# A change to a kernel

A Trainium2 kernel in raw Bass. Each change is traced through the code before it is run; then its result is given, and at the end why.

## The inputs

From the reference program:

~~~python
kernel_name = 'mk_prb_d2_jaxref_r4_85ad11'
~~~

The reference program's inputs, by name, type and shape:

~~~text
L0_attn_encodings: float32 [8, 1024, 256]
L0_attn_attn_W: float32 [256, 768]
L0_attn_attn_b: float32 [768]
L0_attn_out_W: float32 [256, 256]
L0_attn_out_b: float32 [256]
L0_ffn_router_w: float32 [256, 8]
L0_ffn_router_b: float32 [8]
L0_ffn_expert_w: float32 [8, 256, 256]
L0_ffn_expert_b: float32 [8, 256]
L1_attn_W1: float32 [512, 256]
L1_attn_b1: float32 [512]
L1_attn_W2: float32 [256, 512]
L1_attn_b2: float32 [256]
L1_attn_Wq: float32 [256, 256]
L1_attn_Wk: float32 [256, 256]
L1_attn_Wv: float32 [256, 256]
L1_attn_Wo: float32 [256, 256]
L1_ffn_W_exp: float32 [256, 1024]
L1_ffn_b_exp: float32 [1024]
L1_ffn_up_weights: float32 [10, 512, 2, 2]
L1_ffn_up_bias: float32 [1024]
L1_ffn_down_weights: float32 [10, 512, 2, 2]
L1_ffn_W_con: float32 [1024, 256]
L1_ffn_b_con: float32 [256]
L1_ffn_down_bias: float32 [256]
~~~

## The kernel

This version passes the check below. Parts that the changes do not touch are left out, as marked.

~~~python
from contextlib import ExitStack
import numpy as np
import concourse.bass as bass
from concourse import mybir
F32 = mybir.dt.float32
BF16 = mybir.dt.bfloat16
ALU = mybir.AluOpType
ACT = mybir.ActivationFunctionType
AX = mybir.AxisListType.X
P = 128
NB, T, D = 8, 1024, 256
H, HS = 16, 16
QH = 4
NQ = H // QH
TT = T // P
KC = D // P
NE = 8
FH = 1024
HT = FH // P
MH = 2 * D
MT = MH // P
STAGES = 10
HALF = 512
QUARTER = 256
BLK = HS
Q_ORDER = (0, 0, 1, 0, 2, 1)
K_ORDER = (0, 1, 0, 2, 0, 1)
SROWS = BLK * len(Q_ORDER)
MROWS = 3
SCALE = HS ** -0.5
NEG = -1.0e30
BIG = 3.0e38
VC = HS + 1
LN_EPS = 1e-5
EPS = 1e-6
BLOCKS = [(0, 0), (0, 1)]
# ... lines 37 to 39 left out
NBL = len(BLOCKS)
NP_ = NBL * NQ
SLOTS = 3
NTILE = T // P + NE - 1
L0_BLOCKS = [i for i, (which, _) in enumerate(BLOCKS) if which == 0]
N_BANK = 7
HOLD = {"score": 2, "max": 4, "fill": 3}
def layer_of(bi):
    return BLOCKS[bi][0]
def layer(n):
    return BLOCKS[n // NQ][0]
def key_tiles(n, hq):
    return 4 if layer(n) == 0 and hq == 0 else TT
def first_col(n, hq, kt):
    return max(0, kt * P - hq * HALF) if layer(n) == 0 else 0
def diagonal(n, hq, kt):
    return layer(n) == 0 and kt * P >= hq * HALF
def max_width(n, t, half):
    return HALF if layer(n) == 1 else min(HALF, (t + 1) * P - half * HALF)
def max_diagonal(n, t, half):
    return layer(n) == 0 and half == t // 4
FILLS = ("ln_turn", "hy_turn", "values", "router", "qk", "heads", "max_turn", "o_turn",
         "o_proj", "rank", "tile_turn", "expert", "met1", "met2", "ffn1", "ffn2", "fold", "fold_bias", "up_turn")
ON_PE = FILLS + ("score", "product", "max")
PIECES = {"values": 2, "qk": 2, "o_proj": 2, "met1": 2, "met2": 4, "ffn1": 2, "ffn2": 8}
def qk_stages(n):
    out = []
    for half in range(2):
        out += [("qk", (n, half)), ("qk_rest", (n, half))]
    return out + [("stack", (n,))]
def four(kind, bi):
    return [(kind, (bi, t)) for t in range(4)]
def norm_a(bi):
    return four("ln_stats", bi) + [("ln_var", (bi,)), ("ln_rstd", (bi,))]
def norm_b(bi):
    out = four("ln_apply", bi) + four("ln_turn", bi)
    out.append(("ln_bias", (bi,)))
    if layer_of(bi) == 0:
        return out
    return (out + four("hy_clip", bi) + four("hy_square", bi)
            + [(kind, (bi,)) for kind in ("hy_a", "hy_b", "hy_c", "hy_d")] + four("hy_scale", bi) + four("hy_turn", bi))
def router_stages(bi):
    return [(kind, (bi,)) for kind in ("router", "route_a", "route_b", "route_c", "rank", "rank_a", "rank_b", "scatter")]
def expert_stages(bi, lo, hi):
    return [(kind, (bi, j)) for j in range(lo, hi) for kind in ("tile_in", "tile_turn", "expert", "tile_out")]
def combine_stages(bi):
    return [(kind, (bi, t)) for t in range(4) for kind in ("gather", "combine")]
def metric_stages(bi):
    out = []
    for half in range(2):
        out += [("met1", (bi, half, mt)) for mt in range(MT)] + [("met2", (bi, half, pair)) for pair in range(2)]
    return out
def ffn_stages(bi, quarter):
    return [("ffn1", (bi, quarter, hp)) for hp in range(4)] + [("gelu", (bi, quarter)), ("ffn2", (bi, quarter))]
def finish_stages(bi):
    out = []
    for t in range(4):
        out += [("o_turn", (bi, t)), ("o_proj", (bi, t))]
        if layer_of(bi) == 1:
            out += [("o_x0", (bi, t)), ("o_add", (bi, t))]
        out.append(("store", (bi, t)))
    return out
def second_stages(n):
    out, heads = [], None
# ... lines 104 to 118 left out
def first_stages(n):
    out = [("max_init", (n,))] if layer(n) == 0 else []
    return out + [("max", (n, j, t, half)) for j in range(QH) for t in range(TT) for half in range(2)
                  if max_width(n, t, half) > 0]
LOW, HIGH = 7, STAGES - 7
UP, DOWN = 0, 1
FLY_AT = [HT * (2 ** (k + 1) - 2) for k in range(LOW + 1)]
def up_stages():
    out = [("bcon", ()), ("fly", (UP,)), ("fold_bias", ()), ("high_bias", ())] + [("fold", (UP, b2)) for b2 in range(4)]
    out += [("high", (UP, st, g)) for st in range(HIGH) for g in range(2)]
    return out + [("up_turn", (hp,)) for hp in range(4)] + [("bm1", ())]
def down_stages():
    out = [("down_load", ())] + [("high", (DOWN, st, g)) for st in range(HIGH) for g in range(2)]
    return out + [("fly", (DOWN,))] + [("fold", (DOWN, b2)) for b2 in range(4)]
def width_of(kind, args):
    if kind == "score":
        return (HALF - first_col(*args[:3])) / HALF
    if kind == "product":
        return (HALF - first_col(*args)) / HALF
    return max_width(args[0], args[2], args[3]) / HALF
PE_COST = {"ln_turn": 0.46, "hy_turn": 0.46, "heads": 0.46, "rank": 0.12, "tile_turn": 0.23, "o_turn": 0.46, "up_turn": 0.46,
           "max_turn": 0.12, "fold": 0.9, "fold_bias": 0.7, "router": 1.9, "values": 0.9, "qk": 0.9, "expert": 0.9, "met1": 0.9,
           "met2": 0.9, "ffn1": 0.9, "ffn2": 0.9, "o_proj": 0.9}
AFTER = {
    "ln_turn": [("act", 0.6)], "hy_turn": [("act", 0.6)], "heads": [("dve", 0.7)], "rank": [("dve", 0.5)], "tile_turn": [("act", 0.4)],
    "o_turn": [("act", 0.6)], "up_turn": [("act", 0.6)], "max_turn": [("dve", 1.4)],
    "fold": [("act", 0.6)], "fold_bias": [("dve", 0.2)], "high": [("act", 1.6), ("dve", 1.9)], "high_bias": [("dve", 1.5)],
    "router": [("dve", 0.25)], "expert": [("dve", 0.45)], "met1": [("act", 0.69)], "met2": [("act", 0.69), ("dve", 0.5)],
    "ffn1": [("dve", 0.7)], "ffn2": [("dve", 0.7)],
    "ln_stats": [("dve", 0.82)], "ln_var": [("dve", 1.4)], "ln_rstd": [("pool", 1.65)], "ln_apply": [("dve", 1.0)],
    "ln_bias": [("pool", 4.5)], "hy_clip": [("dve", 0.75)], "hy_square": [("dve", 1.05)],
    "hy_a": [("dve", 0.2), ("pool", 1.65)], "hy_b": [("dve", 0.7), ("pool", 1.65)],
    "hy_c": [("dve", 0.7), ("act", 2.8), ("pool", 1.65)], "hy_d": [("dve", 0.6)], "hy_scale": [("dve", 0.75)],
    "route_a": [("dve", 0.45), ("act", 0.3)], "route_b": [("dve", 0.65)], "route_c": [("dve", 0.9)],
    "rank_a": [("dve", 1.3)], "rank_b": [("dve", 2.5)], "scatter": [("pool", 9.0)], "gather": [("pool", 2.4)],
    "tile_in": [("sp", 3.0)], "tile_out": [("sp", 0.6)], "combine": [("dve", 1.0)],
    "gelu": [("act", 4.5)], "o_x0": [("pool", 0.75)], "o_add": [("dve", 0.77)], "max_init": [("dve", 0.08)],
# ... lines 156 to 158 left out
LANDING = {"load": 6.0, "store": 3.0, "stack": 6.0, "down_load": 7.0, "max_turn": 4.0, "scatter": 3.0, "gather": 2.5, "tile_in": 5.0,
# ... lines 160 to 178 left out
def needs(kind, args):
# ... lines 180 to 201 left out
        bi, quad = divmod(a, NQ)
# ... lines 203 to 213 left out
    if kind in ("ln_turn", "hy_turn"):
# ... lines 215 to 217 left out
        if a >= 2:
            out += [("qk", (NQ * (a - 2) + 3, 1)), ("values", (a - 2, 3))]
            out += [("router", (a - 2,))] if layer_of(a - 2) == 0 else []
        return out
    if kind == "values":
        out = [("ln_turn" if layer_of(a) == 0 else "hy_turn", (a, 3))]
        return out + ([("product", (NQ * (a - 2) + 3, 1, TT - 1))] if a >= 2 else [])
    if kind == "router":
        return [("ln_turn", (a, 3))] + ([("qk_rest", (0, 1))] if a == 0 else [])
    if kind == "route_c":
        return [("route_b", args)] + ([("combine", (earlier_l0(a, 2), 3))] if earlier_l0(a, 2) is not None else [])
    if kind == "rank":
        out = [("route_c", args)] + ([("o_add", (last_l1(a), 3))] if last_l1(a) > 1 and last_l1(a) < a - 1 else [])
        return out + ([("combine", (earlier_l0(a, 1), 3))] if a > 1 else [])
    if kind == "tile_in":
        bi, j = args
        was = (bi, j - 1) if j else (earlier_l0(bi, 1), NTILE - 1)
        return [("scatter", (bi,))] + ([("expert", was)] if was[0] is not None else [])
    if kind == "tile_turn":
        return [("tile_in", args)]
    if kind == "expert":
        bi, j = args
# ... lines 240 to 244 left out
        bi, t = args
# ... lines 246 to 272 left out
    if kind in ("fold_bias", "down_load"):
# ... lines 274 to 279 left out
        if args[1:] == (0, 0):
            return [("fold", (UP, 3)), ("high_bias", ())] if a == UP else [("bcon", ())]
        return [("high", (a, args[1], 0) if args[2] else (a, args[1] - 1, 1))]
    if kind == "up_turn":
        return [("high", (UP, HIGH - 1, 1)), ("fold", (DOWN, 3))]
    if kind in ALONE:
        return [(ALONE[kind], args if kind != "ln_var" else (a, 3))]
    return []
ALONE = {"ln_rstd": "ln_var", "ln_bias": "ln_rstd", "hy_clip": "ln_turn", "hy_square": "hy_clip", "hy_b": "hy_a",
         "hy_c": "hy_b", "hy_d": "hy_c", "route_a": "router", "route_b": "route_a", "o_x0": "o_proj",
         "ln_var": "ln_stats", "rank_a": "rank", "rank_b": "rank_a", "high_bias": "fold_bias"}
def earlier_l0(bi, back):
    k = L0_BLOCKS.index(bi) - back
    return L0_BLOCKS[k] if k >= 0 else None
def last_l1(bi):
    return max((b for b in range(bi) if layer_of(b) == 1), default=0)
def spread(items, lo, hi):
    def length(kind, args):
        pe = PE_COST.get(kind, 0.0) * PIECES.get(kind, 1)
        return max([pe, 0.05] + [us for _, us in parts_of(kind, args)])
    total = sum(length(*x) for x in items) or 1.0
    out, at = [], 0.0
    for x in items:
        out.append((lo + (hi - lo) * at / total, x))
        at += length(*x)
    return out
class Desk:
    TO_PE, TO_REST, SLACK, BACKLOG, LATE, EARLY = 0.35, 0.2, 0.05, 0.3, 0.12, 0.15
    def __init__(self, streams):
        self.streams = [list(x) for x in streams]
        self.at = [0] * len(streams)
        self.piece = [0] * len(streams)
        self.clock = dict.fromkeys(("pe", "act", "dve", "pool", "sp"), 0.0)
        self.done, self.order = {}, []
        self.held = {"score": [], "max": [], "fill": []}
        self.user = [None] * N_BANK
        self.bank, self.bank_before = {}, {}
        self.open = None
    def begin(self, k):
        due, (kind, args) = self.streams[k][self.at[k]]
# ... lines 320 to 327 left out
        if kind in ON_PE and kind != "product":
# ... lines 329 to 338 left out
    def free(self, was):
        if was is None:
            return 0.0
        if was[0] == "qk" and layer(was[1][0]) == 0:
            was = ("qk_rest", was[1])
        return self.done.get(was, 1e9)
    def put(self, k, t):
        due, (kind, args) = self.streams[k][self.at[k]]
        pieces, i = PIECES.get(kind, 1), self.piece[k]
        self.order.append((kind, args, i, pieces))
        if kind in ON_PE:
# ... lines 350 to 365 left out
        for engine, us in parts_of(kind, args):
# ... lines 367 to 418 left out
    second, first, ahead, chain, bulk, metric, tiles = [], [], [], [], [], [], []
# ... lines 420 to 425 left out
        bi, q = divmod(n, NQ)
        nb = bi + 1
        more = nb < NBL
# ... lines 429 to 466 left out
M_END, Q_END, UP_END, DOWN_END = 0.88, 0.35, 4.5, 4.0
def signals(kind, args):
    L = layer_of(args[0]) if kind in BY_BLOCK else layer(args[0]) if kind in BY_PERIOD else None
# ... lines 470 to 483 left out
BY_BLOCK = ("values", "o_proj")
BY_PERIOD = ("qk", "qk_rest")
SIGNALS = {
    "load": [], "store": [], "stack": [], "down_load": [],
    "max_init": [("dve_init", 1)], "max": [("pe_max", 1), ("dve_max", 1)], "max_join": [("dve_join", 1)],
    "max_turn": [("pe_fill", 1), ("dve_fill", 1), ("dve_mparts", 3)],
    "ln_stats": [("dve_stats", 1)], "ln_var": [("dve_var", 2)], "ln_rstd": [("pool_rstd", 1)],
    "ln_apply": [("dve_norm", 1)], "ln_turn": [("pe_fill", 1), ("act_fill", 1)], "ln_bias": [("pool_biased", 1)],
    "hy_clip": [("dve_clip", 1)], "hy_square": [("dve_square", 2)],
    "hy_a": [("dve_hy", 1), ("pool_root", 1)], "hy_b": [("dve_hy", 4), ("pool_root", 1)],
    "hy_c": [("dve_hy", 4), ("act_ln", 1), ("pool_root", 1)], "hy_d": [("dve_hy", 3)],
    "hy_scale": [("dve_log", 1)], "hy_turn": [("pe_fill", 1), ("act_fill", 1)],
    "router": [("pe_fill", 1), ("dve_fill", 1)], "rank": [("pe_fill", 1), ("dve_rank", 1), ("dve_fill", 1)],
    "rank_a": [("dve_rank", 5)], "rank_b": [("dve_rank", 12)], "scatter": [], "gather": [], "tile_in": [],
    "tile_out": [], "tile_turn": [("pe_fill", 1), ("act_fill", 1)], "combine": [("dve_comb", 1)],
    "route_a": [("dve_route", 2), ("act_route", 1)],
    "route_b": [("dve_route", 3)], "route_c": [("dve_route", 2), ("dve_gate", 1)],
    "heads": [("pe_fill", 1), ("dve_recip", 1), ("dve_fill", 1)],
    "o_turn": [("pe_fill", 1), ("act_fill", 1)],
    "o_x0": [("pool_x0", 1)], "o_add": [("dve_out", 1)],
    "expert": [("pe_fill", 1), ("dve_fill", 1)],
    "met1": [("pe_fill", 1), ("act_fill", 1)], "met2": [("pe_fill", 1), ("act_fill", 1), ("dve_metric", 1)],
# ... lines 506 to 514 left out
        self.stages, self.bank, self.bank_before = desk.order, desk.bank, desk.bank_before
        self.value, self.rank = {}, {}
        self.steps = {}
        total, count = {}, {}
        for at, (kind, args, i, n) in enumerate(self.stages):
# ... lines 520 to 527 left out
    def after(self, sem, kind, *args):
        return self.value[sem, kind, args]
    def before(self, sem, by, kind, *args):
        return self.value[sem, kind, args] - by
    def so_far(self, sem, at):
        places, values = self.steps[sem]
        k = int(np.searchsorted(places, at))
        return int(values[k - 1]) if k else 0
    def freed(self, kind, args):
        was = self.bank_before[kind, args]
        if was is None:
            return ()
        if was[0] == "qk" and layer(was[1][0]) == 0:
            was = ("qk_rest", was[1])
        emptied = {"score": ("act_exp",), "max": ("dve_max",)}.get(was[0], ("act_fill", "dve_fill"))
        return tuple((sem, self.value[(sem, *was)]) for sem in emptied if (sem, *was) in self.value)
SEMS = ["weights_first", "weights_fly", "weights_rest", "x_in0", "x_in1", "stored0", "stored1", "cleared", "scattered", "tile_in", "tile_out", "gathered",
# ... lines 545 to 552 left out
class Chip:
    def __init__(self, nc, ctx, aps, out):
        def sb(name, shape, dt=F32):
            return ctx.enter_context(nc.sbuf_tensor(name, shape, dt))
        def bank(name):
            return ctx.enter_context(nc.psum_tensor(name, [P, HALF], F32))
        self.sem = {name: ctx.enter_context(nc.semaphore(name)) for name in SEMS}
        self.a, self.out = aps, out
        self.bank = [bank(f"bank{i}") for i in range(N_BANK)]
        self.pv = bank("pv")
        self.ident, self.ident_bf = sb("ident", [P, P]), sb("ident_bf", [P, P], BF16)
# ... lines 564 to 569 left out
        self.rw, self.rb = sb("rw", [P, KC, NE]), sb("rb", [P, NE])
# ... lines 571 to 580 left out
        self.sorted_x = [nc.dram_tensor(f"sorted_x{i}", [NTILE * P, D], F32, kind="Internal").ap() for i in range(2)]
        self.sorted_y = [nc.dram_tensor(f"sorted_y{i}", [NTILE * P, D], F32, kind="Internal").ap() for i in range(2)]
        self.qstack = [sb(f"qstack{i}", [P, QH, T], BF16) for i in range(SLOTS)]
        self.kstack = [sb(f"kstack{i}", [P, QH, T], BF16) for i in range(SLOTS)]
        self.values = [sb(f"values{i}", [P, TT, H, VC]) for i in range(2)]
        self.prob = [sb(f"prob{i}", [P, QH, HALF]) for i in range(2)]
        self.srcT = [sb(f"srcT{i}", [P, KC, T]) for i in range(2)]
# ... lines 588 to 596 left out
        self.turned, self.headsT = sb("turned", [P, HALF]), sb("headsT", [P, HALF])
# ... lines 598 to 606 left out
        self.logit, self.lwork = sb("logit", [P, TT, NE]), sb("lwork", [P, TT, NE])
# ... lines 608 to 612 left out
        at = [TT * NE * k for k in (0, 1, 3, 5, 7)]
        self.rank = self.moved[:, at[0]:at[1]].rearrange("p (t e) -> p t e", t=TT)
        self.total = [self.moved[:, at[k]:at[k + 1]].rearrange("p (t e) -> p t e", t=2 * TT) for k in (1, 2)]
        self.above = self.moved[:, at[3]:at[4]].rearrange("p (t e) -> p t e", t=2 * TT)
        self.tiles = [self.moved[:, at[4] + 2 * NE * k:at[4] + 2 * NE * (k + 1)] for k in range(2)]
        self.x1 = nc.dram_tensor("x1_scratch", [NB, P, TT, D], F32, kind="Internal").ap()
# ... lines 619 to 626 left out
    def hidden(self):
        return self.hid[:].rearrange("p (m n) -> p m n", m=MT)
    def ffn_hidden(self):
        return self.hid[:].rearrange("p (h n) -> p h n", h=HT)
def pairs(v, n=2):
    return v.rearrange("p (t n) -> p t n", t=n)
def over(v, shape):
    return v.rearrange("p (t o) -> p t o", o=1).to_broadcast(shape)
FIRST_WEIGHTS, FLY_WEIGHTS, REST_WEIGHTS = 6, 7, 11
def sync_program(sp, c, o):
    s, a = c.sem, c.a
    def bcast(ap, n):
        return ap.rearrange("(o n) -> o n", o=1).to_broadcast((P, n))
# ... lines 640 to 645 left out
    for rows in c.sorted_x:
# ... lines 647 to 658 left out
    for at, (kind, args, i, pieces) in enumerate(o.stages):
# ... lines 660 to 719 left out
def tensor_program(pe, c, o):
# ... lines 721 to 724 left out
    for at, (kind, args, i, pieces) in enumerate(o.stages):
        last = i == pieces - 1
        if (kind, args) in o.bank:
# ... lines 728 to 741 left out
        elif kind == "product":
# ... lines 743 to 749 left out
            if kt == 0:
                if (n, hq) != (0, 0):
                    pe.wait_ge(s["act_pv"], 2 * n + hq)
                if (quad, hq) == (0, 0):
                    made = "dve_fill" if layer(n) == 0 else "act_fill"
                    pe.wait_ge(s[made], o.after(made, "values", bi, 3))
            for j in range(QH):
                m = pe.matmul(c.pv[32 * j:32 * j + VC, c0:HALF], c.values[bi % 2][:, kt, QH * quad + j, :],
# ... lines 758 to 771 left out
        elif kind in ("ln_turn", "hy_turn"):
            bi, t2 = args
            made = "dve_norm" if kind == "ln_turn" else "dve_log"
            pe.wait_ge(s[made], o.after(made, "ln_apply" if kind == "ln_turn" else "hy_scale", bi, t2))
            for k in range(4):
                m = pe.transpose(bank[:, k * P:(k + 1) * P],
                                 c.tok[bi % 2][:, 2 * t2 + k // 2, (k % 2) * P:(k % 2 + 1) * P], c.ident[:])
            m.then_inc(s["pe_fill"], 1)
        elif kind == "values":
            bi, t2 = args
            if (t2, i) == (0, 0):
                turned = "ln_turn" if layer_of(bi) == 0 else "hy_turn"
                pe.wait_ge(s["act_fill"], o.after("act_fill", turned, bi, 3))
                pe.wait_ge(s["weights_rest"], 16 * REST_WEIGHTS if bi else 0)
            for k in range(KC):
                m = pe.matmul(bank[:, i * D:(i + 1) * D], c.srcT[bi % 2][:, k, (2 * t2 + i) * P:(2 * t2 + i + 1) * P],
                              c.wv[layer_of(bi)][:, k, :], start=(k == 0), stop=(k == KC - 1))
            if last:
                m.then_inc(s["pe_fill"], 1)
        elif kind == "router":
            bi, = args
            pe.wait_ge(s["act_fill"], o.after("act_fill", "ln_turn", bi, 3))
            for t in range(TT):
                for k in range(KC):
                    m = pe.matmul(bank[:, t * NE:(t + 1) * NE], c.srcT[bi % 2][:, k, t * P:(t + 1) * P], c.rw[:, k, :],
                                  start=(k == 0), stop=(k == KC - 1))
            m.then_inc(s["pe_fill"], 1)
        elif kind == "rank":
            pe.wait_ge(s["dve_route"], o.after("dve_route", "route_c", *args))
            hot = c.one_hot[:].rearrange("p t e -> p (t e)")
            pe.matmul(bank[:, 0:TT * NE], c.tri[:], hot, start=True, stop=True)
            pe.matmul(bank[:, TT * NE:2 * TT * NE], c.ones[:], hot, start=True, stop=True).then_inc(s["pe_fill"], 1)
        elif kind == "tile_turn":
            bi, j = args
            pe.wait_ge(s["tile_in"], 32 * (NTILE * L0_BLOCKS.index(bi) + j + 1))
# ... lines 807 to 811 left out
            pe.wait_ge(s["act_fill"], o.after("act_fill", "tile_turn", bi, j))
# ... lines 813 to 815 left out
        elif kind == "qk":
            n, half = args
            bi, quad = divmod(n, NQ)
            L = layer(n)
            if (half, i, quad) == (0, 0, 0):
                turned = "ln_turn" if L == 0 else "hy_turn"
                pe.wait_ge(s["act_fill"], o.after("act_fill", turned, bi, 3))
                if L == 1:
                    pe.wait_ge(s["weights_rest"], 16 * REST_WEIGHTS)
# ... lines 825 to 834 left out
        elif kind == "max_turn":
            n, = args
            pe.wait_ge(s["dve_join"], n + 1)
            pe.transpose(bank[0:QH * TT, 0:P], c.negmax[:], c.ident[:]).then_inc(s["pe_fill"], 1)
        elif kind == "o_turn":
            bi, t2 = args
            if t2 == 0:
                pe.wait_ge(s["dve_fill"], o.after("dve_fill", "heads", NQ * bi + NQ - 1, 1))
                pe.wait_ge(s["weights_rest"], 16 * REST_WEIGHTS)
            for k in range(4):
# ... lines 845 to 847 left out
        elif kind == "o_proj":
            bi, t2 = args
            L = layer_of(bi)
            if i == 0:
                pe.wait_ge(s["act_fill"], o.after("act_fill", "o_turn", bi, t2))
            for k in range(KC):
                m = pe.matmul(bank[:, i * D:(i + 1) * D], c.turned[:, (2 * i + k) * P:(2 * i + k + 1) * P],
# ... lines 855 to 857 left out
        elif kind == "met1":
            bi, half, mt = args
            if (half, mt, i) == (0, 0, 0):
                pe.wait_ge(s["act_fill"], o.after("act_fill", "ln_turn", bi, 3))
            m = pe.matmul(bank[:], c.wm1[:, i, mt * P:(mt + 1) * P], c.normT[:, i, half * HALF:(half + 1) * HALF],
                          start=(i == 0), stop=last)
            if last:
                m.then_inc(s["pe_fill"], 1)
        elif kind == "met2":
            bi, half, pair = args
            if i == 0 or (pair == 0):
                pe.wait_ge(s["act_fill"], o.after("act_fill", "met1", bi, half, i))
            m = pe.matmul(bank[:], c.wm2[:, i, pair, :], c.hidden()[:, i, :], start=(i == 0), stop=last)
            if last:
# ... lines 872 to 919 left out
def scalar_program(act, c, o):
    s = c.sem
    act.wait_ge(s["pool_const"], POOL_CONSTS)
    act.activation(c.logit[:, 0, :], c.power[:, 0, :], ACT.Exp).then_inc(s["act_warm"], 1)
    for x in c.kstack:
        act.copy(x[SROWS:SROWS + MROWS, :, :].rearrange("r j t -> r (j t)").rearrange("r (a b) -> r a b", b=P),
                 c.ones[SROWS:SROWS + MROWS, :].rearrange("r (o b) -> r o b", o=1).to_broadcast((MROWS, QH * T // P, P))).then_inc(s["act_ones"], 1)
    act.wait_ge(s["weights_first"], 16 * FIRST_WEIGHTS)
    n_score = 0
    for at, (kind, args, i, pieces) in enumerate(o.stages):
        if i < pieces - 1:
            continue
        if (kind, args) in o.bank:
# ... lines 933 to 942 left out
        elif kind == "product":
# ... lines 944 to 947 left out
            if (n, hq) != (0, 0):
                was = (n, 0) if hq == 1 else (n - 1, 1)
                act.wait_ge(s["pe_fill"], o.after("pe_fill", "heads", *was))
            act.copy(c.headsT[:], c.pv[:]).then_inc(s["act_pv"], 1)
        elif kind in ("ln_turn", "hy_turn"):
            bi, t2 = args
# ... lines 954 to 957 left out
        elif kind == "values" and layer_of(args[0]) == 1:
            bi, t2 = args
            act.wait_ge(s["pe_fill"], o.after("pe_fill", "values", bi, t2))
            if bi < 4 and t2 == 0:
                act.wait_ge(s["pool_const"], POOL_CONSTS)
            act.copy(c.values[bi % 2][:, 2 * t2:2 * t2 + 2, :, 0:HS],
                     bank[:].rearrange("p (t h d) -> p t h d", t=2, h=H)).then_inc(s["act_fill"], 1)
        elif kind == "qk":
            n, half = args
            quad = n % NQ
            k0 = 64 if n % 2 == 0 else 0
            act.wait_ge(s["pe_fill"], o.after("pe_fill", "qk", n, half))
            if layer(n) == 0:
                if half == 0 and n:
# ... lines 972 to 974 left out
            else:
                act.wait_ge(s["pool_lo"], o.so_far("pool_lo", at))
                act.copy(c.rest[k0:k0 + 64, :], bank[k0:k0 + 64, :]).then_inc(s["act_fill"], 1)
        elif kind == "stack" and args == (0,):
            act.wait_ge(s["pool_lo"], o.after("pool_lo", "qk_rest", 0, 1))
            for r, pk in enumerate(K_ORDER):
                act.dma_start(c.kstack[0][r * BLK:(r + 1) * BLK, :, :], c.part[pk][64:P, :]).then_inc(s["stack_in0"], 16)
        elif kind == "tile_turn":
            act.wait_ge(s["pe_fill"], o.after("pe_fill", "tile_turn", *args))
            act.copy(c.xT_tile[:].rearrange("p c n -> p (c n)"), bank[:, 0:KC * P]).then_inc(s["act_fill"], 1)
        elif kind == "route_a":
            act.wait_ge(s["dve_route"], o.after("dve_route", "route_a", *args))
            act.activation(c.logit[:], c.lwork[:], ACT.Exp).then_inc(s["act_route"], 1)
        elif kind == "hy_c":
            act.wait_ge(s["dve_hy"], o.before("dve_hy", 4, "hy_c", *args) + 1)
            act.activation(c.small[:, 8, :], c.small[:, 6, :], ACT.Ln).then_inc(s["act_ln"], 1)
        elif kind == "o_turn":
            act.wait_ge(s["pe_fill"], o.after("pe_fill", "o_turn", *args))
            act.copy(c.turned[:], bank[:]).then_inc(s["act_fill"], 1)
        elif kind == "met1":
            bi, half, mt = args
            if (half, mt) == (0, 0):
                act.wait_ge(s["dve_bm1"], 1)
            act.wait_ge(s["pe_fill"], o.after("pe_fill", "met1", *args))
            act.activation(c.hidden()[:, mt, :], bank[:], ACT.Tanh, bias=c.bm1[:, mt:mt + 1]).then_inc(s["act_fill"], 1)
        elif kind == "met2":
            bi, half, pair = args
            if bi > 2 and (half, pair) == (0, 0):
                was = max(b for b in range(bi) if layer_of(b) == 1)
                act.wait_ge(s["dve_fill"], o.after("dve_fill", "qk", NQ * was + NQ - 1, 1))
            act.wait_ge(s["pe_fill"], o.after("pe_fill", "met2", *args))
            act.activation(c.metric[:, pair, half * HALF:(half + 1) * HALF], bank[:], ACT.Tanh,
                           bias=c.bm2[:, pair:pair + 1]).then_inc(s["act_fill"], 1)
# ... lines 1008 to 1011 left out
        elif kind == "fold":
            chain, b2 = args
            act.wait_ge(s["pe_fill"], o.after("pe_fill", "fold", *args))
            rows = (c.up, c.wcon)[chain]
            act.copy(rows[:, 2 * b2:2 * b2 + 2, :], bank[:].rearrange("p (h d) -> p h d", h=2)).then_inc(s["act_fill"], 1)
        elif kind == "high":
            chain, st, g = args
            if chain == UP:
                act.wait_ge(s["act_fill"], o.after("act_fill", "fold", UP, 3))
            else:
                act.wait_ge(s["weights_fly"], 16 * FLY_WEIGHTS)
# ... lines 1023 to 1035 left out
DVE_CONSTS = 4
FLY_MATRIX = ((0, 1, 2, 3), (0, 2, 1, 3))
def high_pairs(c, chain, st, g):
    rows = (c.up, c.wcon)[chain]
    m = st if chain == UP else HIGH - 1 - st
    out = []
    for k in (2 * g, 2 * g + 1):
        x = k // 2 ** m * 2 ** (m + 1) + k % 2 ** m
        out.append((rows[:, x, :], rows[:, x + 2 ** m, :], [c.high_w[:, chain, m, r, k:k + 1] for r in FLY_MATRIX[chain]]))
    return out
def vector_program(dve, c, o):
# ... lines 1047 to 1053 left out
    for at, (kind, args, i, pieces) in enumerate(o.stages):
        if i < pieces - 1:
            continue
        if (kind, args) in o.bank:
# ... lines 1058 to 1084 left out
            dve.tensor_tensor(c.mrest[:], src, c.mpart[:, 0, :], ALU.subtract).then_inc(s["dve_fill"], 1)
# ... lines 1086 to 1115 left out
        elif kind == "hy_clip":
            bi, t2 = args
            dve.wait_ge(s["pe_fill"], o.after("pe_fill", "ln_turn", bi, t2))
            for t in (2 * t2, 2 * t2 + 1):
                m = dve.tensor_scalar(c.tok[bi % 2][:, t, :], c.tok[bi % 2][:, t, :], 8.0, -8.0, ALU.min, ALU.max)
# ... lines 1121 to 1133 left out
        elif kind == "hy_b":
            had = o.before("dve_hy", 4, "hy_b", *args)
            S = c.small
# ... lines 1137 to 1144 left out
        elif kind == "hy_c":
            had = o.before("dve_hy", 4, "hy_c", *args)
            S = c.small
            dve.wait_ge(s["pool_root"], o.after("pool_root", "hy_b", *args))
            dve.tensor_tensor(S[:, 6, :], S[:, 6, :], S[:, 3, :], ALU.add).then_inc(s["dve_hy"], 1)
            dve.wait_ge(s["dve_hy"], had)
# ... lines 1151 to 1155 left out
        elif kind == "hy_d":
            had = o.before("dve_hy", 3, "hy_d", *args)
            S = c.small
            dve.wait_ge(s["pool_root"], o.after("pool_root", "hy_c", *args))
            dve.tensor_scalar(S[:, 10, :], S[:, 10, :], EPS, None, ALU.add).then_inc(s["dve_hy"], 1)
            dve.wait_ge(s["dve_hy"], had + 1)
            dve.reciprocal(S[:, 10, :], S[:, 10, :]).then_inc(s["dve_hy"], 1)
            dve.wait_ge(s["dve_hy"], had + 2)
            dve.wait_ge(s["act_ln"], o.after("act_ln", "hy_c", *args))
            dve.scalar_tensor_tensor(out=S[:, 11, :], in0=S[:, 8, :], scalar=1e-3, in1=S[:, 10, :], op0=ALU.max,
                                     op1=ALU.mult).then_inc(s["dve_hy"], 1)
        elif kind == "hy_scale":
            bi, t2 = args
            y = c.tok[bi % 2]
            if t2 == 0:
                dve.wait_ge(s["dve_hy"], o.after("dve_hy", "hy_d", bi))
                dve.tensor_tensor(y[:, :, 0:1], c.small[:, 7, :].rearrange("p (t o) -> p t o", o=1),
                                  c.small[:, 11, :].rearrange("p (t o) -> p t o", o=1), ALU.mult)
            for t in (2 * t2, 2 * t2 + 1):
                m = dve.tensor_scalar(y[:, t, 1:D], y[:, t, 1:D], c.small[:, 11, t:t + 1], None, ALU.mult)
            m.then_inc(s["dve_log"], 1)
        elif kind == "values" and layer_of(args[0]) == 0:
            bi, t2 = args
            dve.wait_ge(s["pe_fill"], o.after("pe_fill", "values", bi, t2))
            dve.tensor_tensor(c.values[bi % 2][:, 2 * t2:2 * t2 + 2, :, 0:HS],
                              bank[:].rearrange("p (t h d) -> p t h d", t=2, h=H),
                              c.b0v[:].rearrange("p (o h d) -> p o h d", o=1, h=H).to_broadcast((P, 2, H, HS)),
                              ALU.add).then_inc(s["dve_fill"], 1)
        elif kind == "router":
            bi, = args
            dve.wait_ge(s["pe_fill"], o.after("pe_fill", "router", bi))
            if bi == 0:
                dve.wait_ge(s["pool_const"], POOL_CONSTS)
                dve.wait_ge(s["weights_first"], 16 * FIRST_WEIGHTS)
                dve.wait_ge(s["act_warm"], 1)
            dve.tensor_tensor(c.logit[:], bank[:, 0:TT * NE].rearrange("p (t n) -> p t n", t=TT),
                              c.rb[:].rearrange("p (o n) -> p o n", o=1).to_broadcast((P, TT, NE)),
                              ALU.add).then_inc(s["dve_fill"], 1)
        elif kind == "route_a":
            had = o.before("dve_route", 2, "route_a", *args)
            dve.wait_ge(s["dve_fill"], o.after("dve_fill", "router", *args))
            dve.tensor_reduce(c.lmax[:], c.logit[:], AX, ALU.max).then_inc(s["dve_route"], 1)
            dve.wait_ge(s["dve_route"], had + 1)
            dve.tensor_tensor(c.lwork[:], c.logit[:], over(c.lmax[:], (P, TT, NE)), ALU.subtract).then_inc(s["dve_route"], 1)
        elif kind == "route_b":
            had = o.before("dve_route", 3, "route_b", *args)
            dve.wait_ge(s["act_route"], o.after("act_route", "route_a", *args))
            dve.tensor_scalar(c.lwork[:], c.lwork[:], 0.0, None, ALU.is_equal).then_inc(s["dve_route"], 1)
            dve.wait_ge(s["dve_route"], had + 1)
            dve.tensor_tensor(c.lwork[:], c.lwork[:], c.first_wins[:], ALU.mult).then_inc(s["dve_route"], 1)
            dve.wait_ge(s["dve_route"], had + 2)
            dve.tensor_reduce(c.lmax[:], c.lwork[:], AX, ALU.max).then_inc(s["dve_route"], 1)
        elif kind == "route_c":
            had = o.before("dve_route", 2, "route_c", *args)
            dve.wait_ge(s["dve_route"], had)
            dve.tensor_reduce(c.lsum[:], c.logit[:], AX, ALU.add).then_inc(s["dve_route"], 1)
            dve.tensor_tensor(c.one_hot[:], c.lwork[:], over(c.lmax[:], (P, TT, NE)), ALU.is_equal).then_inc(s["dve_route"], 1)
            dve.wait_ge(s["dve_route"], had + 1)
            dve.reciprocal(c.gates[L0_BLOCKS.index(args[0]) % 2][:], c.lsum[:]).then_inc(s["dve_gate"], 1)
        elif kind == "rank":
            dve.wait_ge(s["pe_fill"], o.after("pe_fill", "rank", *args))
            if o.so_far("dve_comb", at):
                dve.wait_ge(s["dve_comb"], o.so_far("dve_comb", at))
# ... lines 1219 to 1222 left out
            for x in c.tiles:
                dve.memset(x[:, 0:NE], 0.0)
            dve.tensor_copy(c.rank, bank[:, 0:TT * NE].rearrange("p (t e) -> p t e", t=TT)).then_inc(s["dve_rank"], 1)
            dve.tensor_copy(c.total[0][:, TT:2 * TT, :], bank[:, TT * NE:2 * TT * NE].rearrange(
                "p (t e) -> p t e", t=TT)).then_inc(s["dve_fill"], 1)
        elif kind == "rank_a":
            had = o.before("dve_rank", 5, "rank_a", *args)
            dve.wait_ge(s["dve_fill"], o.after("dve_fill", "rank", *args))
            for k, by in enumerate((1, 2, 4)):
                of, to = c.total[k % 2], c.total[1 - k % 2]
# ... lines 1233 to 1242 left out
            dve.tensor_reduce(c.tiles[0][:, NE:2 * NE], c.above[:, 0:NE, :], AX, ALU.add).then_inc(s["dve_rank"], 1)
        elif kind == "rank_b":
# ... lines 1245 to 1247 left out
            for k, by in enumerate((1, 2, 4)):
                of, to = c.tiles[k % 2], c.tiles[1 - k % 2]
                dve.wait_ge(s["dve_rank"], had + k)
                dve.tensor_tensor(to[:, NE:2 * NE], of[:, NE:2 * NE], of[:, NE - by:2 * NE - by],
                                  ALU.add).then_inc(s["dve_rank"], 1)
            dve.tensor_tensor(c.rank, c.rank, c.total[1][:, TT - 1:2 * TT - 1, :], ALU.add).then_inc(s["dve_rank"], 1)
            dve.wait_ge(s["dve_rank"], had + 4)
            first = c.tiles[1][:, NE - 1:2 * NE - 1].rearrange("p (o e) -> p o e", o=1).to_broadcast((P, TT, NE))
            dve.scalar_tensor_tensor(out=c.rank, in0=first, scalar=float(P), in1=c.rank, op0=ALU.mult,
                                     op1=ALU.add).then_inc(s["dve_rank"], 1)
            dve.wait_ge(s["dve_rank"], had + 5)
            dve.tensor_tensor(c.rank, c.rank, c.one_hot[:], ALU.mult).then_inc(s["dve_rank"], 1)
            dve.wait_ge(s["dve_rank"], had + 6)
            dve.tensor_reduce(c.placef[:], c.rank, AX, ALU.add).then_inc(s["dve_rank"], 1)
            dve.wait_ge(s["dve_rank"], had + 7)
            dve.tensor_copy(c.place[par][:], c.placef[:]).then_inc(s["dve_rank"], 1)
            ends = c.tiles[1][:, NE:2 * NE].rearrange("p (o e) -> p o e", o=1).to_broadcast((P, 2 * TT, NE))
            dve.tensor_tensor(c.above, ends, over(c.tile_no[:], (P, 2 * TT, NE)), ALU.is_le).then_inc(s["dve_rank"], 1)
            dve.wait_ge(s["dve_rank"], had + 9)
            dve.tensor_reduce(c.total[0][:, 0:2, :].rearrange("p a e -> p (a e)"), c.above, AX, ALU.add).then_inc(s["dve_rank"], 1)
# ... lines 1268 to 1271 left out
            dve.tensor_copy(c.tile_ex[par][:], c.total[0][:, 2:4, :].rearrange("p a e -> p (a e)")).then_inc(s["dve_rank"], 1)
# ... lines 1273 to 1276 left out
            dve.tensor_tensor(c.y_tile[:], bank[:, 0:D], c.w_tile[:, KC, :], ALU.add).then_inc(s["dve_fill"], 1)
# ... lines 1278 to 1336 left out
                dve.tensor_tensor(view, pairs(bank[:]), view, ALU.add).then_inc(s["dve_fill"], 1)
# ... lines 1338 to 1344 left out
                dve.tensor_scalar(c.moved[:], bank[:], 0.1, 8.0, ALU.mult, ALU.min).then_inc(s["dve_fill"], 1)
# ... lines 1346 to 1375 left out
            dve.tensor_tensor(view, pairs(bank[:]), view, ALU.add).then_inc(s["dve_fill"], 1)
# ... lines 1377 to 1411 left out
            dve.tensor_copy(c.bexp[:], bank[:, 0:HT]).then_inc(s["dve_fill"], 1)
# ... lines 1413 to 1434 left out
POOL_CONSTS = 20 + 2 * TT
# ... lines 1436 to 1452 left out
    for values in c.values:
        pool.memset(values[:, :, :, HS:VC], 1.0).then_inc(s["pool_const"], 1)
    pool.wait_ge(s["pool_const"], POOL_CONSTS)
    for at, (kind, args, i, pieces) in enumerate(o.stages):
# ... lines 1457 to 1523 left out
        elif kind in ("hy_a", "hy_b", "hy_c"):
# ... lines 1525 to 1532 left out
def build(nc, aps, out):
    order = Order()
    with ExitStack() as ctx:
        chip = Chip(nc, ctx, aps, out)
        with nc.Block() as block:
            block.sync(lambda e: sync_program(e, chip, order))
            block.tensor(lambda e: tensor_program(e, chip, order))
            block.scalar(lambda e: scalar_program(e, chip, order))
            block.vector(lambda e: vector_program(e, chip, order))
            block.gpsimd(lambda e: gpsimd_program(e, chip, order))
def kernel(**inputs):
# ... lines 1544 to 1546 left out
    def rows(w):
        return w.reshape(w.shape[0] // P, P, -1).transpose(1, 0, 2)
    def quad_cols(w):
        w = w.reshape(*w.shape[:-1], NQ, QH, HS)
        return np.swapaxes(w, -1, -2).reshape(*w.shape[:-3], NQ, QH * HS)
    def qk_cols(q, k):
        q, k = quad_cols(q), quad_cols(k)
        even = np.concatenate([q, k], -1)
        odd = np.concatenate([k, q], -1)
        pick = [even[..., i, :] if i % 2 == 0 else odd[..., i, :] for i in range(NQ)]
        return np.stack(pick, -2)
# ... lines 1558 to 1607 left out
    for name, v in host.items():
        v = np.ascontiguousarray(v)
        arrays["in_" + name] = v
        aps[name] = nc.dram_tensor("in_" + name, v.shape, mybir.dt.from_np(v.dtype), kind="ExternalInput").ap()
    out = nc.dram_tensor("out", (NB, T, D), F32, kind="ExternalOutput").ap()
# ... lines 1613 to 1616 left out
~~~

## The check

Each version is built for the chip and then run in the instruction-level simulator with its race detector on. The run must end, and the outputs must be finite and agree with the reference within bounds. A version can fail by a data race, a semaphore race, a deadlock, NaN or inf, wrong values, a read of memory that it has not written, or a refusal by the build. The simulator fills memory that was never written with NaN and refuses most reads of bytes that still belong to an earlier tile.

## Change 1, to the kernel above

~~~diff
--- before.py
+++ after.py
@@ -58,7 +58,7 @@
     return HALF if layer(n) == 1 else min(HALF, (t + 1) * P - half * HALF)
 def max_diagonal(n, t, half):
     return layer(n) == 0 and half == t // 4
-FILLS = ("ln_turn", "hy_turn", "values", "router", "qk", "heads", "max_turn", "o_turn",
+FILLS = ("ln_turn", "hy_turn", "values", "router", "router_turn", "qk", "heads", "max_turn", "o_turn",
          "o_proj", "rank", "tile_turn", "expert", "met1", "met2", "ffn1", "ffn2", "fold", "fold_bias", "up_turn")
 ON_PE = FILLS + ("score", "product", "max")
 PIECES = {"values": 2, "qk": 2, "o_proj": 2, "met1": 2, "met2": 4, "ffn1": 2, "ffn2": 8}
@@ -79,7 +79,7 @@
     return (out + four("hy_clip", bi) + four("hy_square", bi)
             + [(kind, (bi,)) for kind in ("hy_a", "hy_b", "hy_c", "hy_d")] + four("hy_scale", bi) + four("hy_turn", bi))
 def router_stages(bi):
-    return [(kind, (bi,)) for kind in ("router", "route_a", "route_b", "route_c", "rank", "rank_a", "rank_b", "scatter")]
+    return [(kind, (bi,)) for kind in ("router", "router_turn", "route_a", "route_b", "route_c", "rank", "rank_a", "rank_b", "scatter")]
 def expert_stages(bi, lo, hi):
     return [(kind, (bi, j)) for j in range(lo, hi) for kind in ("tile_in", "tile_turn", "expert", "tile_out")]
 def combine_stages(bi):
@@ -137,13 +137,13 @@
         return (HALF - first_col(*args)) / HALF
     return max_width(args[0], args[2], args[3]) / HALF
 PE_COST = {"ln_turn": 0.46, "hy_turn": 0.46, "heads": 0.46, "rank": 0.12, "tile_turn": 0.23, "o_turn": 0.46, "up_turn": 0.46,
-           "max_turn": 0.12, "fold": 0.9, "fold_bias": 0.7, "router": 1.9, "values": 0.9, "qk": 0.9, "expert": 0.9, "met1": 0.9,
+           "max_turn": 0.12, "fold": 0.9, "fold_bias": 0.7, "router": 0.9, "router_turn": 0.8, "values": 0.9, "qk": 0.9, "expert": 0.9, "met1": 0.9,
            "met2": 0.9, "ffn1": 0.9, "ffn2": 0.9, "o_proj": 0.9}
 AFTER = {
     "ln_turn": [("act", 0.6)], "hy_turn": [("act", 0.6)], "heads": [("dve", 0.7)], "rank": [("dve", 0.5)], "tile_turn": [("act", 0.4)],
     "o_turn": [("act", 0.6)], "up_turn": [("act", 0.6)], "max_turn": [("dve", 1.4)],
     "fold": [("act", 0.6)], "fold_bias": [("dve", 0.2)], "high": [("act", 1.6), ("dve", 1.9)], "high_bias": [("dve", 1.5)],
-    "router": [("dve", 0.25)], "expert": [("dve", 0.45)], "met1": [("act", 0.69)], "met2": [("act", 0.69), ("dve", 0.5)],
+    "router": [("act", 1.2)], "router_turn": [("dve", 0.25)], "expert": [("dve", 0.45)], "met1": [("act", 0.69)], "met2": [("act", 0.69), ("dve", 0.5)],
     "ffn1": [("dve", 0.7)], "ffn2": [("dve", 0.7)],
     "ln_stats": [("dve", 0.82)], "ln_var": [("dve", 1.4)], "ln_rstd": [("pool", 1.65)], "ln_apply": [("dve", 1.0)],
     "ln_bias": [("pool", 4.5)], "hy_clip": [("dve", 0.75)], "hy_square": [("dve", 1.05)],
@@ -286,7 +286,7 @@
         return [(ALONE[kind], args if kind != "ln_var" else (a, 3))]
     return []
 ALONE = {"ln_rstd": "ln_var", "ln_bias": "ln_rstd", "hy_clip": "ln_turn", "hy_square": "hy_clip", "hy_b": "hy_a",
-         "hy_c": "hy_b", "hy_d": "hy_c", "route_a": "router", "route_b": "route_a", "o_x0": "o_proj",
+         "hy_c": "hy_b", "hy_d": "hy_c", "route_a": "router_turn", "router_turn": "router", "route_b": "route_a", "o_x0": "o_proj",
          "ln_var": "ln_stats", "rank_a": "rank", "rank_b": "rank_a", "high_bias": "fold_bias"}
 def earlier_l0(bi, back):
     k = L0_BLOCKS.index(bi) - back
@@ -493,7 +493,7 @@
     "hy_a": [("dve_hy", 1), ("pool_root", 1)], "hy_b": [("dve_hy", 4), ("pool_root", 1)],
     "hy_c": [("dve_hy", 4), ("act_ln", 1), ("pool_root", 1)], "hy_d": [("dve_hy", 3)],
     "hy_scale": [("dve_log", 1)], "hy_turn": [("pe_fill", 1), ("act_fill", 1)],
-    "router": [("pe_fill", 1), ("dve_fill", 1)], "rank": [("pe_fill", 1), ("dve_rank", 1), ("dve_fill", 1)],
+    "router": [("pe_fill", 1), ("act_fill", 1)], "router_turn": [("pe_fill", 1), ("dve_fill", 1)], "rank": [("pe_fill", 1), ("dve_rank", 1), ("dve_fill", 1)],
     "rank_a": [("dve_rank", 5)], "rank_b": [("dve_rank", 12)], "scatter": [], "gather": [], "tile_in": [],
     "tile_out": [], "tile_turn": [("pe_fill", 1), ("act_fill", 1)], "combine": [("dve_comb", 1)],
     "route_a": [("dve_route", 2), ("act_route", 1)],
@@ -791,10 +791,16 @@
         elif kind == "router":
             bi, = args
             pe.wait_ge(s["act_fill"], o.after("act_fill", "ln_turn", bi, 3))
+            for k in range(KC):
+                for half in range(2):
+                    m = pe.matmul(bank[32 * half:32 * half + NE, :], c.rw[:, k, :],
+                                  c.srcT[bi % 2][:, k, half * HALF:(half + 1) * HALF], start=(k == 0), stop=(k == KC - 1))
+            m.then_inc(s["pe_fill"], 1)
+        elif kind == "router_turn":
+            pe.wait_ge(s["act_fill"], o.after("act_fill", "router", *args))
             for t in range(TT):
-                for k in range(KC):
-                    m = pe.matmul(bank[:, t * NE:(t + 1) * NE], c.srcT[bi % 2][:, k, t * P:(t + 1) * P], c.rw[:, k, :],
-                                  start=(k == 0), stop=(k == KC - 1))
+                rows = slice(32 * (t // 4), 32 * (t // 4) + NE)
+                m = pe.transpose(bank[:, t * NE:(t + 1) * NE], c.turned[rows, t % 4 * P:(t % 4 + 1) * P], c.ident[rows, rows])
             m.then_inc(s["pe_fill"], 1)
         elif kind == "rank":
             pe.wait_ge(s["dve_route"], o.after("dve_route", "route_c", *args))
@@ -988,6 +994,10 @@
         elif kind == "hy_c":
             act.wait_ge(s["dve_hy"], o.before("dve_hy", 4, "hy_c", *args) + 1)
             act.activation(c.small[:, 8, :], c.small[:, 6, :], ACT.Ln).then_inc(s["act_ln"], 1)
+        elif kind == "router":
+            act.wait_ge(s["pe_fill"], o.after("pe_fill", "router", *args))
+            act.copy(c.turned[0:NE, :], bank[0:NE, :])
+            act.copy(c.turned[32:32 + NE, :], bank[32:32 + NE, :]).then_inc(s["act_fill"], 1)
         elif kind == "o_turn":
             act.wait_ge(s["pe_fill"], o.after("pe_fill", "o_turn", *args))
             act.copy(c.turned[:], bank[:]).then_inc(s["act_fill"], 1)
@@ -1181,9 +1191,9 @@
                               bank[:].rearrange("p (t h d) -> p t h d", t=2, h=H),
                               c.b0v[:].rearrange("p (o h d) -> p o h d", o=1, h=H).to_broadcast((P, 2, H, HS)),
                               ALU.add).then_inc(s["dve_fill"], 1)
-        elif kind == "router":
+        elif kind == "router_turn":
             bi, = args
-            dve.wait_ge(s["pe_fill"], o.after("pe_fill", "router", bi))
+            dve.wait_ge(s["pe_fill"], o.after("pe_fill", "router_turn", bi))
             if bi == 0:
                 dve.wait_ge(s["pool_const"], POOL_CONSTS)
                 dve.wait_ge(s["weights_first"], 16 * FIRST_WEIGHTS)
@@ -1193,7 +1203,7 @@
                               ALU.add).then_inc(s["dve_fill"], 1)
         elif kind == "route_a":
             had = o.before("dve_route", 2, "route_a", *args)
-            dve.wait_ge(s["dve_fill"], o.after("dve_fill", "router", *args))
+            dve.wait_ge(s["dve_fill"], o.after("dve_fill", "router_turn", *args))
             dve.tensor_reduce(c.lmax[:], c.logit[:], AX, ALU.max).then_inc(s["dve_route"], 1)
             dve.wait_ge(s["dve_route"], had + 1)
             dve.tensor_tensor(c.lwork[:], c.logit[:], over(c.lmax[:], (P, TT, NE)), ALU.subtract).then_inc(s["dve_route"], 1)
~~~

### Trace

1. The diff in order.
 - `FILLS` gains "router_turn", so `ON_PE` gains it and it draws one of the `N_BANK` = 7 banks.
 - `router_stages` puts "router_turn" between "router" and "route_a".
 - `PE_COST`: router 1.9 becomes 0.9, and router_turn is 0.8. `AFTER`: router has act 1.2, router_turn has dve 0.25.
 - `ALONE`: route_a needs router_turn, which needs router.
 - `SIGNALS`: router gives pe_fill and act_fill, router_turn gives pe_fill and dve_fill.
 - PE: router writes `bank[32*half:32*half+8, :]`. router_turn transposes `c.turned` rows 0:8 and 32:40 into `bank[:, 0:64]`.
 - Scalar: new router branch, two copies into `c.turned`.
 - Vector: the logit add moves to router_turn, and route_a waits on it.

2. Signal counts. PE increments pe_fill once in each branch. Scalar increments act_fill once, on the second copy. Vector increments dve_fill once in router_turn. These equal `SIGNALS`. The first ACT copy has no increment; ScalarE is a strict FIFO, and the increment sits on the later of two copies from the same engine. Counts agree.

3. Does any reader keep the old key? `o.after("dve_fill", "router", ...)` in route_a is changed to router_turn, and the vector wait on pe_fill is changed too. `freed` tries ("act_fill", "dve_fill") and takes whichever key exists: for a bank last used by router it finds act_fill after the copies, for router_turn it finds dve_fill. `needs` for "ln_turn" still names ("router", (a-2,)), and only router reads `srcT`, so its meaning holds. The hidden parts of `needs`, `begin` and `put` cannot be traced.

4. Router matmuls. `c.rw[:, k, :]` is [128, 8] and the moving operand is [128, 512], so the output is [8, 512] fp32, 2048 bytes, exactly one bank. Issue order: k=0 half=0 (partitions 0:8, start), k=0 half=1 (32:40, start), k=1 half=0 (stop), k=1 half=1 (stop). Does the second start clear the first group's bits? The Trainium skill's PSUM page makes the zero region the bank times the 32-partition quadrants written, so quadrant 0 keeps its bits while quadrant 1 is cleared. Both groups accumulate properly. Both use all 128 contraction rows, so they differ by column tile, not row tile.

5. Copies and values. Scalar waits for pe_fill after router, then reads only partitions 0:8 and 32:40, all 512 columns, all written. It writes the same partitions of `c.turned`, a [128, 512] fp32 tile. Starts at 0 and 32 are fine. No unwritten byte is read.

6. Transposes, by index. t=0: rows 0:8, columns 0:128, to bank columns 0:8. t=3: rows 0:8, columns 384:512, to 24:32. t=4: rows 32:40, columns 0:128, to 32:40. t=7: rows 32:40, columns 384:512, to 56:64. Token 512+0 lies in half 1 column 0, so t=4 is right. `c.ident[rows, rows]` for 32:40 is the diagonal block, an 8×8 identity on the same partitions as the input. Output [128, 8] matches. The vector add reads columns 0:64 as [P, 8, 8]. Mathematically the logits are as before.

7. Are those eight PE writes ordered? t=0..3 take their operands from partitions 0:8, row group 0. t=4..7 take them from 32:40, row group 1. Each output covers partitions 0:127 of one bank. Nothing stands between t=3 and t=4: no wait, only `m.then_inc` after t=7. Disjoint columns (24:32 against 32:40) do not help, since each bank in a partition is one RAM. The Trainium skill's PSUM page says two TensorE writes from different row tiles of one tiling mode into one bank and quadrant raise a collision, at 4 or more fp32 columns; here each transpose streams 8 columns. Matmuls are issued in order, yet the TensorE page has different row tiles running concurrently about 4 ns apart. In-order completion does not separate their writes. So t=3 and t=4 are an unordered bank access. The removed loop used all 128 rows for each matmul and had no such pair. The suspicion stands.

8. Who else uses `c.turned`? The scalar o_turn branch copies all of it, and PE o_proj reads `c.turned[:, ...]`. Suppose the PE order is o_turn, router, o_proj. Scalar copies o_turn, then its router branch waits only for pe_fill after router, which precedes o_proj. It overwrites partitions 0:8 and 32:40 while o_proj may still need them. No wait names o_proj.

9. The opposite interleave: PE order router, o_turn, router_turn. Scalar's o_turn copy waits for pe_fill after o_turn, which does not cover router_turn, so it replaces the logits before they are transposed. If router_turn precedes o_turn on PE, the ordered matmul completions and that wait do close it. Which interleave occurs rests on `begin`, `needs` and the streams, whose lines are left out. The diff adds no need between router, router_turn, o_turn and o_proj, and a fill now sits in each gap. This is possible rather than certain.

10. Remaining places. `c.logit` is warmed by the activation and guarded by `act_warm` at bi == 0; that guard travels with the branch. The router_turn PE wait on act_fill covers both copies. No allocation is added. The `weights_first` wait for `c.rw` on PE lies in omitted lines.

11. Ranking. The row-tile pair inside router_turn occurs in every block-0-layer router on every schedule, beginning with bi = 0: two PE writes into one bank from row groups 0 and 1 with nothing between. The `c.turned` reuse depends on the schedule, and would most likely also be a race on memory. Arithmetic, counts and shapes close. The forecast is a conflict in the PSUM bank, reported as a race, with some chance that the simulator treats PE writes as fully ordered and the streams never interleave the two uses of `c.turned`.

Verdict before the run: it fails with a data race (chance of passing: 23 in 100).

### Result

The version failed with a data race.

~~~text
PsumBankConflict: PSUM bank conflict (core 0): PE WRITE(bank0) and the earlier PE WRITE(bank0) both use PSUM bank 0, partitions 0-31, and nothing orders them: the earlier instruction is PE instruction #28 and engine PE is only synchronized with PE instructions through #24. PSUM collision: two Tensor Engine matmuls from different row tiles (stationary operands at SBUF partitions 0 and 32, tiling mode 32x128) write the same PSUM bank quadrant (partitions 0-127 and 0-127) without ordering. The PE array runs different row tiles of one tiling mode concurrently; on trn2 this is NRT error 1004 (PSUM_COLLISION) at 4 or more fp32 columns per matmul and silently wrong sums at 1-2 columns.
Prior Instruction I-3607 :  PE Matmult out=[dt.float32@bank0_set+24:[[512, 128], [1, 8]]] in=[dt.float32@ident_set:[[128, 8], [1, 8]], dt.float32@turned_set+384:[[512, 8], [1, 128]]] start_tensor_calc=True stop_tensor_calc=True is_transpose=True tile_size=(32, 128) tile_position=(0, 0) 
Current Instruction I-3608 :  PE Matmult out=[dt.float32@bank0_set+32:[[512, 128], [1, 8]]] in=[dt.float32@ident_set+4128:[[128, 8], [1, 8]], dt.float32@turned_set+16384:[[512, 8], [1, 128]]] start_tensor_calc=True stop_tensor_calc=True is_transpose=True tile_size=(32, 128) tile_position=(32, 0) 
~~~

## Trying a fix

Step 7 found this fault. I-3607, PE instruction #28, is t=3 at bank0 offset 24 from row tile 0; I-3608 is t=4 at offset 32 from row tile 32. PE is synchronized only through #24. An extra `pe_fill` increment at t=3, and a wait on it, must separate the halves.

~~~diff
--- before.py
+++ after.py
@@ -494,5 +494,5 @@
     "hy_c": [("dve_hy", 4), ("act_ln", 1), ("pool_root", 1)], "hy_d": [("dve_hy", 3)],
     "hy_scale": [("dve_log", 1)], "hy_turn": [("pe_fill", 1), ("act_fill", 1)],
-    "router": [("pe_fill", 1), ("act_fill", 1)], "router_turn": [("pe_fill", 1), ("dve_fill", 1)], "rank": [("pe_fill", 1), ("dve_rank", 1), ("dve_fill", 1)],
+    "router": [("pe_fill", 1), ("act_fill", 1)], "router_turn": [("pe_fill", 2), ("dve_fill", 1)], "rank": [("pe_fill", 1), ("dve_rank", 1), ("dve_fill", 1)],
     "rank_a": [("dve_rank", 5)], "rank_b": [("dve_rank", 12)], "scatter": [], "gather": [], "tile_in": [],
     "tile_out": [], "tile_turn": [("pe_fill", 1), ("act_fill", 1)], "combine": [("dve_comb", 1)],
@@ -802,4 +802,7 @@
                 rows = slice(32 * (t // 4), 32 * (t // 4) + NE)
                 m = pe.transpose(bank[:, t * NE:(t + 1) * NE], c.turned[rows, t % 4 * P:(t % 4 + 1) * P], c.ident[rows, rows])
+                if t == TT // 2 - 1:
+                    m.then_inc(s["pe_fill"], 1)
+                    pe.wait_ge(s["pe_fill"], o.before("pe_fill", 1, "router_turn", *args))
             m.then_inc(s["pe_fill"], 1)
         elif kind == "rank":
~~~

The wait holds t=4 until t=3 has completed, and matmuls complete in order, so t=0 to t=2 are covered too. `SIGNALS` now counts both increments, and `before` with 1 names the first of them, so later `pe_fill` totals should agree. The main risk is the one in steps 8 and 9: the left-out streams may place `router` or `router_turn` between `o_turn` and `o_proj`, and a race on `c.turned` would then show. Chance of passing: 64 in 100.

The patched version passed the check.

The run confirms that the added increment and wait order t=3 before t=4 and that the new count of 2 agrees with every later wait the check exercised; the patched version was not run on a chip. The patch cures the fault. It gives up the overlap of the two row tiles at that point. The `c.turned` race that the forecast feared, a guess at left-out streams, did not show in this order; no wait was added against it.

## Why change 1 failed

The rule is in the message and in the Trainium skill's PSUM page: different row tiles may not write one bank quadrant at the same time, and disjoint columns do not help. In the passing kernel, each router matmul contracted over all 128 rows, so there was one row tile and queue order sufficed. A chip would be harmed: the message gives error 1004 on trn2 at 4 or more fp32 columns per matmul, and here there are 8.

The trace in hindsight. The forecast was right, by the true cause: step 7 decided it.

Step 3 is false as written in "only router reads `srcT`": the printed `values` branch also reads `c.srcT`. It holds between `router` and `router_turn`, which is all that the step's conclusion needs.

Step 9 is false in "The diff adds no need between router, router_turn, o_turn and o_proj": it adds `"router_turn": "router"` to `ALONE`. The diff adds no need that ties either to `o_turn` or `o_proj`.

Steps 8 and 9 rest on left-out scheduling lines. Their `c.turned` hazard is not in the message. The patched version shares that buffer in the same way and passed, so its order likely avoids the overlap. Step 11's doubt whether the simulator orders all PE writes is settled: it does not across row tiles of one tiling mode that write the same PSUM bank quadrant.

To carry over. Where matmuls or transposes contract over fewer than 128 rows, compare the start partitions of their stationary operands: if two of them lie in different row tiles of one tiling mode and only queue order stands between them, they must not write the same PSUM bank quadrant, even in disjoint columns.
